# A change to a kernel

A Trainium2 kernel in raw Bass. Each change is traced through the code before it is run; then its result is given, and at the end why.

## The inputs

The reference program's inputs, by name, type and shape:

~~~text
x: float32 [3125, 256]
src: int32 [53125]
dst: int32 [53125]
L0_gnn_W: float32 [256, 256]
L0_gnn_b: float32 [256]
L0_gnn_alpha: float32 [1]
L0_mix_w_qkv: float32 [256, 768]
L0_mix_b_qkv: float32 [768]
L0_mix_kln_g: float32 [32]
L0_mix_kln_b: float32 [32]
L0_mix_vln_g: float32 [32]
L0_mix_vln_b: float32 [32]
L0_mix_w1: float32 [256, 256]
L0_mix_b1: float32 [256]
L0_mix_w2: float32 [256, 256]
L0_mix_b2: float32 [256]
L0_ffn_Wr: float32 [256, 8]
L0_ffn_br: float32 [8]
L0_ffn_W1: float32 [8, 256, 256]
L0_ffn_b1: float32 [8, 256]
L0_ffn_g1: float32 [8, 256]
L0_ffn_be1: float32 [8, 256]
L0_ffn_m1: float32 [8, 256]
L0_ffn_v1: float32 [8, 256]
L0_ffn_W2: float32 [8, 256, 256]
L0_ffn_b2: float32 [8, 256]
L0_ffn_g2: float32 [8, 256]
L0_ffn_be2: float32 [8, 256]
L0_ffn_m2: float32 [8, 256]
L0_ffn_v2: float32 [8, 256]
L0_ffn_Wo: float32 [8, 256, 256]
L0_ffn_bo: float32 [8, 256]
~~~

## The kernel

This version passes the check below. Parts that the changes do not touch are left out, as marked.

~~~python
import numpy as np
import concourse.bass as bass
from concourse import mybir
from contextlib import ExitStack
N, D, E = 3125, 256, 53125
P = 112
NT = 28
NP = P * NT
TG = 4
NG = NT // TG
GN = TG * P
LAST = N - (NT - 1) * P
EXP = 8
HC = 32
NH2 = 2 * D // HC
EP, EC, ECP = 125, 425, 432
CH = 24
# ... lines 18 to 26 stand in the diff
WS = WIN // 128
US = 8
SCALE = 2048.0
# ... lines 30 to 35 left out
def build(nc, x_d, edges_d, wffn_d, bn_d, wsm_d, col_d, row_d, bo_d, out_d):
    f32, f32r, f16, i32 = mybir.dt.float32, mybir.dt.float32r, mybir.dt.float16, mybir.dt.int32
    ACT = mybir.ActivationFunctionType
    ALU = mybir.AluOpType
    AX = mybir.AxisListType.X
    ds = bass.ds
    table_d = nc.dram_tensor("table_d", [NP, 2 * D], f16).ap()
    xc_d = nc.dram_tensor("xc_d", [NP, D], f32).ap()
    self_d = nc.dram_tensor("self_d", [NP, D], f32).ap()
    xnT_d = nc.dram_tensor("xnT_d", [NT, 128, 4 * P], f32).ap()
    cnt_d = nc.dram_tensor("cnt_d", [2, NP], f32).ap()
    ctx = ExitStack()
    with ctx:
        def sb(name, shape, dt, where=ctx):
            return where.enter_context(nc.sbuf_tensor(name, shape, dt))
# ... lines 51 to 53 left out
        win = sb("win", [128, NT, WS, 2], i32)
# ... lines 55 to 57 left out
        ident = sb("ident", [128, 128], f32)
        tbase = sb("tbase", [128, NT], f32)
# ... lines 60 to 63 left out
        bnsc = sb("bnsc", [128, 2, EXP, 2], f32)
        bnbi = sb("bnbi", [128, 2, EXP, 2], f32)
# ... lines 66 to 68 left out
        ro = sb("ro", [P, NT], f32)
# ... lines 70 to 78 stand in the diff
        ags = sb("ags", [P, TG, D], f32)
        pro = ExitStack()
        x_all = sb("x_all", [P, NT, D], f32, pro)
        edg = sb("edg", [EP, EC, 2], i32, pro)
# ... lines 83 to 85 left out
        xT = sb("xT", [128, XT, 2, 2, P], f32r, pro)
        sb("xT_rest", [128, 2 * (CA + CB) * CH - 2 * XT * 4 * P + 8], f16, pro)
        xn = sb("xn", [P, NT, D], f32, pro)
# ... lines 89 to 92 left out
        posn = sb("posn", [EP, EC], f32, pro)
        viol = sb("viol", [EP, EC], f32, pro)
        wsm = sb("wsm", [128, 2, SW], f32, pro)
        pro_small = dict(
            col=[128, 6], rowv=[128, RW], bn=[128, 2, 5, EXP, 2], bntmp=[128, 2, EXP, 2],
            nxt=[EP, 2], vs=[EP, 2], cnt_ab=[2 * CA, 2 * CB], cnt_t=[NT, 2, P], tot=[NT, 2], ltri=[NT, NT],
# ... lines 99 to 105 stand in the diff
        for k, s in pro_small.items():
            T[k] = sb("p_" + k, s, i32 if k == "nxt" else f32, pro)
# ... lines 108 to 111 left out
        def pair_buf(n):
            if n < TB_SLOTS:
# ... lines 114 to 119 stand in the diff
        fb_d = sb("fb_d", [EP, 1], f32, pro)
        fb_w = sb("fb_w", [EP, 3, NT], f32, pro)
# ... lines 122 to 152 left out
        h1 = sb("h1", [128, 2, 2, GN], f32r)
# ... lines 154 to 160 stand in the diff
        AGG = B[6]
        MP = B[7][:P, 0:D]
        MT = B[7][:, D:D + 2 * P]
        ML = B[7][:P, D + 2 * P:D + 2 * P + TG * EXP]
        S = {n: sem(n) for n in (
            "edges_in nxt_in x_in0 x_in1 x_in2 x_in3 wsm_in col_in row_in bn_in bo_in w_in0 w_in1 w_in2 w_in3 w_in4 w_in5 w_in6 w_in7 "
# ... lines 167 to 175 stand in the diff
            "g_ps g_act g_hi g_lo r_ps r_lg r_max r_sub r_exp r_sum w_ready xg_in bs_in0 bs_in1 row_added bs_used "
# ... lines 177 to 180 left out
        def after(eng, name, value):
            if not isinstance(value, int) or value > 0:
                eng.wait_ge(S[name], value + 1 if name in FROM_ONE else value)
        def settle(eng):
            eng.sem_inc(S["settled"], 1)
# ... lines 186 to 202 left out
        @block.sync
# ... lines 204 to 210 stand in the diff
            sp.dma_start(T["rowv"][:, :], row_d.to_broadcast([128, RW])).then_inc(S["row_in"], 16)
# ... lines 212 to 214 left out
            sp.wait_ge(S["consts"], 1)
# ... lines 216 to 221 stand in the diff
                             T["cnt_ab"][r:2 * CA:2, CB * r:CB * r + CB]).then_inc(S["cnt_out"], 16)
# ... lines 223 to 242 stand in the diff
                sp.dma_start(bs[:, k, 1, :], self_d[ds(t * P, P), :]).then_inc(S[f"bs_in{k}"], 16)
            def load_xg(q):
                settle(sp)
                sp.dma_start(xg[:, :, :, :, :].rearrange("p t h c n -> p t (h c n)").bitcast(f32),
                             xnT_d[ds(q * TG, TG), :, :].rearrange("t p n -> p t n")).then_inc(S["xg_in"], 16)
            sp.sem_inc(S["out_sent"], 1)
# ... lines 249 to 278 left out
        def _(pool):
            n = [0]
            def link(ins):
                n[0] += 1
                ins.then_inc(S["pool_link"], 1)
                pool.wait_ge(S["pool_link"], n[0])
# ... lines 285 to 311 left out
            pool.tensor_scalar(T["a1"][:, 2:3], T["rowv"][:P, R_A:R_A + 1], -1.0, -1.0, ALU.mult, ALU.add)
            link(pool.tensor_scalar(T["a1"][:, 1:2], T["rowv"][:P, R_A:R_A + 1], -1.0, 1.0, ALU.mult, ALU.add))
# ... lines 314 to 316 left out
            def gather_unit(t, u):
                for s in range(US):
                    pool.indirect_dma_start(
                        G[:, u, s, :], None, table_d,
# ... lines 321 to 327 stand in the diff
            for n_pair in range(NT // 2):
                pool.wait_ge(S["tb_ready"], n_pair + 1)
# ... lines 330 to 342 stand in the diff
                        .then_inc(S["fb_idx"], 1)
                    pool.wait_ge(S["fb_idx"], j + 1)
                    settle(pool)
                    pool.indirect_dma_start(fb_g[:, :], None, table_d,
                                            bass.IndirectOffsetOnAxis(ap=fb_e[:, 0:1], axis=0))\
                        .then_inc(S["fb_gath"], 16)
                pool.wait_ge(S["fb_scaled"], NT)
                pool.dma_start(self_d.rearrange("(t p) d -> p t d", p=P), x_all[:, :, :], accum_op=ALU.add)\
                    .then_inc(S["fb_add"], 16)
                pool.wait_ge(S["fb_add"], 16)
                pool.wait_ge(S["fb_neg"], 1)
                pool.dma_start(xc_d.rearrange("(t p) d -> p t d", p=P), x_all[:, :, :], accum_op=ALU.add)\
# ... lines 355 to 361 stand in the diff
            act.wait_ge(S["consts"], 2)
            for i in range(4):
                act.wait_ge(S["ln_var"], 7 * i + 7)
                act.activation(T["rstd"][:, 7 * i:7 * i + 7], T["mv"][:, 7 * i:7 * i + 7, 1], ACT.Sqrt,
                               bias=epsc[:P, :]).then_inc(S["ln_std"], 1)
                act.wait_ge(S["ln_ready"], i + 1)
                with act.Fori(7 * i, 7 * i + 7) as t:
                    act.activation(xn[:, ds(t, 1), :], x_all[:, ds(t, 1), :], ACT.Identity,
                                   bias=T["nmr"][:, ds(t, 1)], scale=T["rstd"][:, ds(t, 1)])\
# ... lines 371 to 384 left out
            act.wait_ge(S["dinv_sb"], 1)
# ... lines 386 to 388 left out
            act.activation(wkv[:, 0, :, :], wsm[:, :, O_KV:O_KV + 512], ACT.Copy).then_inc(S["wrest_hi"], 1)
# ... lines 390 to 446 stand in the diff
            act.sem_inc(S["pro_over"], 1)
            act.wait_ge(S["pro_over"], 3)
            act.wait_ge(S["fb_over"], 1)
            for k in range(XT):
                act.wait_ge(S[f"xT_out{k}"], 16 * (NT // XT))
# ... lines 452 to 482 left out
            def agg_high(q, t):
                after(act, "mp_ps", q * 8 + t if t else q * 8 - 4)
                act.wait_ge(S["mt_ps"], (mt_count(q, A_AT[t]) if t else a0_count(q)) + 1)
                act.activation(aT[:, 0, :, :], mt_of(q, t).rearrange("p (c n) -> p c n", c=2), ACT.Copy)\
                    .then_inc(S["mt_hi"], 1)
# ... lines 488 to 506 left out
            weights_high(0)
# ... lines 508 to 530 stand in the diff
                if prepare:
                    agg_high(q, 0)
# ... lines 533 to 575 left out
        def _(dve):
            n = [0]
            def link(ins):
                n[0] += 1
                ins.then_inc(S["dve_link"], 1)
                dve.wait_ge(S["dve_link"], n[0])
# ... lines 582 to 595 left out
            def one_hots(c, k):
                after(dve, "one_free", c - 1)
                for one, iota, m, i in ((oneA, iotaA, CA, 0), (oneB, iotaB, CB, 1)):
                    dve.tensor_tensor(one[:, k, :, :, :],
                                      iota[:, :, :].rearrange("p (o m) h -> p o m h", o=1)
# ... lines 601 to 607 stand in the diff
            dve.memset(ab_f[:, :, EC:ECP], -1.0)
            link(dve.tensor_copy(ab_f[:, :, 0:EC], ab_i[:, :, :]))
# ... lines 610 to 625 left out
            bnv = T["bn"]
            dve.tensor_scalar(T["bntmp"][:, :, :, :], bnv[:, :, 4, :, :], BN_EPS, None, ALU.add).then_inc(S["bn_v"], 1)
            with dve.Fori(2, NCH // 2 - 1) as i:
# ... lines 629 to 647 stand in the diff
                link(dve.reduce_sum(T["gm"][:, c, :], wv, axis=AX))
                link(dve.tensor_scalar(T["gm"][:, c, :], T["gm"][:, c, :], -1.0 / HC, None, ALU.mult))
                ins = dve.tensor_tensor(wv, wv, bc_in(T["gm"][:, c, :], HC), ALU.add)
# ... lines 651 to 663 left out
            link(dve.tensor_scalar(T["deg"][:, :], CNT[:P, 128:128 + NT], 1.0, None, ALU.add))
            dve.tensor_scalar(T["deg"][:, :], T["deg"][:, :], 1.0, None, ALU.max).then_inc(S["deg_sb"], 1)
# ... lines 666 to 677 left out
            def table_low(n):
                dve.wait_ge(S["xs_hi"], n + 1)
                buf = pair_buf(n)
                for m in range(2):
                    t = n * 2 + m
                    ins = dve.scalar_tensor_tensor(out=buf[:, m, 1, :], in0=xn[:, t, :], scalar=T["dS"][:, t:t + 1],
                                                   in1=buf[:, m, 0, :], op0=ALU.mult, op1=ALU.subtract)
# ... lines 685 to 690 stand in the diff
            dve.tensor_tensor(bkvs[32:33, :], T["bkv"][32:33, :], T["sq"][32:33, :], ALU.subtract)\
                .then_inc(S["wrest_lo"], 1)
# ... lines 693 to 735 stand in the diff
                    dve.wait_ge(S["dl_ready"], t + 1)
                after(dve, "unit_done", t * 2 + (half - 1))
                dve.tensor_tensor(oh[:, half, :, :], iota_rep[:, :, :], bc_out(dl[:, half * US:half * US + US], P),
                                  ALU.is_equal).then_inc(S["oh_ready"], 1)
            def agg_sum(t, dst):
                dve.wait_ge(S["alo_ready"], t + 1)
# ... lines 742 to 763 stand in the diff
                    .then_inc(S["wrest_lo"], 1)
            dve.wait_ge(S["kv_sum"], NT + 1)
# ... lines 766 to 777 left out
            for b in range(4):
                w = slice(32 * b, 32 * b + 32)
# ... lines 780 to 825 stand in the diff
                c = slice(128 * h, 128 * h + 128)
                dve.tensor_tensor(T["rT"][:, h, c], T["rT"][:, h, c], ident[:, :], ALU.add).then_inc(S["rT_sb"], 1)
# ... lines 828 to 854 left out
            def agg_own(q, t, src):
                if t == 0:
                    after(dve, "mt_ps", mt_count(q - 1, A_AT[3]) + 1)
                else:
                    dve.wait_ge(S["mt_ps"], (mt_count(q, A_AT[t - 1]) if t > 1 else a0_count(q)) + 1)
                dve.wait_ge(S[f"bs_in{t % 2}"], q * 64 + (t // 2 * 32 + 32))
                dve.wait_ge(S["agg_evac"], q * TG + (t + 2))
                dve.scalar_tensor_tensor(out=ag2[:, :], in0=bs[:, t % 2, 1, :], scalar=ro[:, ds(q * TG + t, 1)],
                                         in1=src, op0=ALU.mult, op1=ALU.add).then_inc(S["ag_ready"], 1)
                dve.tensor_tensor(bs[:, t % 2, 0, :], bs[:, t % 2, 0, :], brow[:, :], ALU.add)\
                    .then_inc(S["row_added"], 1)
            def agg_add(q, t):
                after(dve, "ag_ready", q * TG + t)
                agg_sum(q * TG + t, ag1[:, :])
                agg_own(q, t, ag1[:, :])
            def agg_cut(q, t):
                dve.wait_ge(S["mt_hi"], q * 8 + (t + 1))
                dve.tensor_tensor(aT[:, 1, :, :], mt_of(q, t).rearrange("p (c n) -> p c n", c=2),
                                  aT[:, 0, :, :].bitcast(f32), ALU.subtract).then_inc(S["mt_lo"], 1)
# ... lines 874 to 919 left out
            def add_expert(g, e):
                for t in range(TG):
# ... lines 922 to 930 left out
                    dve.scalar_tensor_tensor(out=acc[:, t, :], in0=YP[t], scalar=wn[:, t, e:e + 1],
                                             in1=xb[:, t, :] if e == 0 else acc[:, t, :],
                                             op0=ALU.mult, op1=ALU.add).then_inc(S["y_used"], 1)
            agg_own(0, 0, ags[:, 0, :])
            agg_cut(0, 0)
# ... lines 936 to 959 stand in the diff
# ... lines 960 to 1018 left out
        def _(pe):
# ... lines 1020 to 1040 left out
            pe.matmul(MSC[0:1, M_ST:M_ST + NT], T["tot"][:, 0:1], T["ltri"][:, :], start=True, stop=True)\
                .then_inc(S["start_ps"], 1)
            pe.wait_ge(S["stf_sb"], 1)
            pe.matmul(MSC[:, M_BC:M_BC + NT], ones[0:1, :], T["stf"][:, :], start=True, stop=True)
            pe.matmul(MSC[0:1, M_FL:M_FL + 1], T["vs"][:, 0:1], ones[:EP, 0:1], start=True, stop=False)
            pe.matmul(MSC[0:1, M_FL:M_FL + 1], T["tot"][:, 1:2], ones[:NT, 0:1], start=False, stop=True)\
# ... lines 1047 to 1086 stand in the diff
                if half == 0:
                    pe.wait_ge(S["agg_evac"], t + 1)
                for s in range(US):
# ... lines 1090 to 1121 stand in the diff
                pe.matmul(TRP[h][:, 0:D], T["kvs"][:, h, :], wsm[:, h, O_WQ:O_WQ + D], start=True, stop=True)
# ... lines 1123 to 1250 left out
            def bias(g, t, last):
                small_bank(mt_count(g, W_AT - last) + 1, g * 8 + (4 + t))
# ... lines 1253 to 1269 stand in the diff
                    agg_transpose(q, 0)
# ... lines 1271 to 1342 left out
~~~

## The check

Each version is built for the chip and then run in the instruction-level simulator with its race detector on. The run must end, and the outputs must be finite and agree with the reference within bounds. A version can fail by a data race, a semaphore race, a deadlock, NaN or inf, wrong values, a read of memory that it has not written, or a refusal by the build. The simulator fills memory that was never written with NaN and refuses most reads of bytes that still belong to an earlier tile.

## Change 1, to the kernel above

~~~diff
--- before.py
+++ after.py
@@ -18,9 +18,11 @@
 NCH = ECP // CH
 CA, CB = NP // 64, 64
 WIN = 2048
-KV_PEEL, KV_BODY, KV_LOOP = 4, 8, 2
-KV_REST = KV_PEEL + KV_BODY * KV_LOOP
-UNIT_TURNS = (2, 6)
+UNIT_TURNS = {3: (0, 0), 7: (0, 1), 10: (1, 0), 14: (1, 1), 17: (2, 0), 20: (2, 1), 24: (3, 0)}
+HOT_TURNS = {1: (0, 0), 2: (0, 1), 5: (1, 0), 9: (1, 1), 12: (2, 0), 16: (2, 1), 19: (3, 0), 22: (3, 1)}
+EVAC_TURNS = {9: 0, 16: 1, 22: 2}
+CHECK_TURN = 16
+KVB = 3
 XT = 4
 TB_SLOTS = 7
 CONSTS = 16
@@ -70,9 +72,6 @@
         br_b = sb("br_b", [P, EXP], f32)
         epsc = sb("epsc", [128, 1], f32)
         flag = sb("flag", [1, 1], i32)
-        starts = sb("starts", [1, NT], i32)
-        stbc = sb("stbc", [128, NT], f32)
-        iotaP = sb("iotaP", [128, P], f32)
         alo = sb("alo", [P, D], f32)
         apl = sb("apl", [P, 1], f32)
         brow = sb("brow", [P, D], f32)
@@ -99,7 +98,7 @@
             ones=[128, 128], stf=[1, NT], deg=[P, NT], dinv=[P, NT], dS=[P, NT],
             bst=[P, 7, 6], mv=[P, NT, 2], rstd=[P, NT], nmr=[P, NT], a1=[P, 3],
             gm=[128, 2, NH2], gb=[33, NH2], bkv=[33, 512], one33=[33, P],
-            vsum=[P, D], sq=[P, 512], s2=[P, 2, NH2], kvn=[P, 2, 514], xc=[P, 2, D],
+            vsum=[P, D], sq=[P, 512], s2=[P, 2, 2, NH2], kvn=[P, KVB, 514],
             kvs=[128, 2, 128], kvt=[128, 2, 2, 128], rT=[128, 2, D], rb=[128, 2],
         )
         T = {}
@@ -114,6 +113,9 @@
                 return tb16[:, n, :, :, :]
             i = 2 * (n - TB_SLOTS)
             return G[:P, i // US, i % US:i % US + 2, :].rearrange("p m (h d) -> p m h d", h=2)
+        starts = sb("starts", [1, NT], i32, pro)
+        stbc = sb("stbc", [128, NT], f32, pro)
+        iotaP = sb("iotaP", [128, P], f32, pro)
         fb_e = sb("fb_e", [EP, 2], i32, pro)
         fb_g = sb("fb_g", [EP, 2 * D], f16, pro)
         fb_o = sb("fb_o", [EP, P], f16, pro)
@@ -154,7 +156,7 @@
         h2 = sb("h2", [128, 2, 2, GN], f32r)
         B = [ctx.enter_context(nc.psum_tensor(f"bank{i}", [128, 512], f32)) for i in range(8)]
         TRP = [B[0], B[1]]
-        KVP = [B[2], B[3]]
+        KVP = [B[2], B[3], B[5]]
         KA, KS, CNT, MSC = B[4], B[5], B[6], B[7]
         H1P, H2P = [B[0], B[1]], [B[2], B[3]]
         YP = [B[4][:P, 0:D], B[4][:P, D:2 * D], B[5][:P, 0:D], B[5][:P, D:2 * D]]
@@ -167,9 +169,9 @@
             "settled consts pool_link dve_link dve_loop_link "
             "ln_var ln_std ln_ready xn_ready one_ready one_free cnt_ps cnt_sb cnt_out cnt_in tot_sb cntT_ps "
             "start_ps starts_sb stf_sb flag_ps flag_sb deg_sb deg_sqrt dinv_sb xc_out "
-            "xs_hi tb_ready tb_out own_out win_in "
+            "xs_hi tb_ready tb_out own_out win_in0 win_in1 win_in2 win_in3 "
             "wkv_ready wrest_hi wrest_lo w_hi w_lo bn_v bn_sd bn_ready rT_ps rT_sb wm_ps wm_hi wm_lo pro_over "
-            "xc_ready tr_ps xT_hi xT_lo xT_out0 xT_out1 xT_out2 xT_out3 kv_ps sq_ready s2_ready sd_ready kn_ready v_added kv_sum kvs_sb "
+            "tr_ps xT_hi xT_lo xT_out0 xT_out1 xT_out2 xT_out3 kv_ps sq_ready s2_ready sd_ready kn_ready v_added kv_sum kvs_sb "
             "fb_zero fb_link fb_wt fb_idx fb_gath fb_oh fb_mm fb_sum fb_res fb_scaled fb_add fb_neg fb_over "
             "gath0 gath1 dl_ready unit_done oh_ready agg_evac alo_ready ag_ready "
             "mt_ps mt_hi mt_lo mp_ps mp_free st_ready var_ready std_ready rs_ready nmr_ready xn2_ready "
@@ -204,7 +206,8 @@
         def _(sp):
             e3 = edges_d.rearrange("(p j) two -> p j two", p=EP)
             xv = x_d.rearrange("(t p) d -> p t d", p=P)
-            sp.dma_start(edg[:, :, :], e3).then_inc(S["edges_in"], 16)
+            for r in (slice(0, 120), slice(120, EP)):
+                sp.dma_start(edg[r, :, :], e3[r, :, :]).then_inc(S["edges_in"], 16)
             for i in range(4):
                 sp.dma_start(x_all[:, 7 * i:7 * i + 7, :], xv[:, 7 * i:7 * i + 7, :]).then_inc(S[f"x_in{i}"], 16)
             sp.dma_start(T["nxt"][0:EP - 1, :], e3[1:EP, 0, :]).then_inc(S["nxt_in"], 16)
@@ -216,6 +219,13 @@
             for t in range(TG):
                 sp.dma_start(bo4[EXP * t:EXP * t + EXP, t, :], bo_d).then_inc(S["bo_in"], 16)
             sp.dma_start(wst[:, :, :, :], wffn_d[:, 0, :, :, :]).then_inc(S["w_in0"], 16)
+            for i in range(4):
+                sp.wait_ge(S["xn_ready"], 7 * i + 7)
+                sp.dma_start(self_d.rearrange("(t p) d -> p t d", p=P)[:, 7 * i:7 * i + 7, :],
+                             xn[:, 7 * i:7 * i + 7, :]).then_inc(S["own_out"], 16)
+                if i == 0:
+                    sp.dma_start(xc_d.rearrange("(a b) d -> a (b d)", a=64),
+                                 x_d.rearrange("(a b) d -> a (b d)", a=64)).then_inc(S["xc_out"], 16)
             sp.wait_ge(S["cnt_sb"], 1)
             for r in range(2):
                 sp.dma_start(cnt_d[r, :].rearrange("(a b) -> a b", b=CB),
@@ -223,20 +233,20 @@
             sp.wait_ge(S["cnt_out"], 32)
             sp.dma_start(T["cnt_t"][:, :, :], cnt_d.rearrange("r (t p) -> t r p", p=P)).then_inc(S["cnt_in"], 16)
             ef = edges_d.rearrange("e two -> (e two)")
+            def load_window(t):
+                after(sp, f"win_in{t % 4}", t // 4 * 16)
+                v = sp.value_load(starts[0:1, t:t + 1], min_val=0, max_val=E - WIN)
+                sp.dma_start(win[:, t, :, :].rearrange("p s two -> p (s two)"),
+                             ef[ds(v * 2, 2 * WIN)].rearrange("(p k) -> p k", p=128)).then_inc(S[f"win_in{t % 4}"], 16)
             sp.wait_ge(S["starts_sb"], 1)
-            with sp.Fori(0, NT) as t:
-                v = sp.value_load(starts[0:1, ds(t, 1)], min_val=0, max_val=E - WIN)
-                sp.dma_start(win[:, ds(t, 1), :, :].rearrange("p o s two -> p o (s two)"),
-                             ef[ds(v * 2, 2 * WIN)].rearrange("(p o k) -> p o k", p=128, o=1))\
-                    .then_inc(S["win_in"], 16)
-                sp.wait_ge(S["win_in"], (t + 1) * 16)
-                settle(sp)
-            for i in range(4):
-                sp.wait_ge(S["xn_ready"], 7 * i + 7)
-                sp.dma_start(self_d.rearrange("(t p) d -> p t d", p=P)[:, 7 * i:7 * i + 7, :],
-                             xn[:, 7 * i:7 * i + 7, :]).then_inc(S["own_out"], 16)
-            sp.dma_start(xc_d.rearrange("(a b) d -> a (b d)", a=64), x_d.rearrange("(a b) d -> a (b d)", a=64))\
-                .then_inc(S["xc_out"], 16)
+            for t in range(4):
+                load_window(t)
+            for t in range(NT):
+                sp.wait_ge(S["xT_lo"], t + 1)
+                sp.dma_start(xnT_d[t, :, :], xT[:, t % XT, :, :, :].rearrange("p h c n -> p (h c n)").bitcast(f32))\
+                    .then_inc(S[f"xT_out{t % XT}"], 16)
+                if t + 4 < NT:
+                    load_window(t + 4)
             def load_base(t, k):
                 settle(sp)
                 sp.dma_start(bs[:, k, 0, :], xc_d[ds(t * P, P), :]).then_inc(S[f"bs_in{k}"], 16)
@@ -321,7 +331,7 @@
                         bass.IndirectOffsetOnAxis(ap=win[:, t, u * US + s, 0:1], axis=0),
                     ).then_inc(S[f"gath{u}"], 16)
             def tile_gathers(t):
-                pool.wait_ge(S["win_in"], (t + 1) * 16)
+                pool.wait_ge(S[f"win_in{t % 4}"], (t // 4 + 1) * 16)
                 for u in range(2):
                     after(pool, "unit_done", t * 2 - 1 + u)
                     gather_unit(t, u)
@@ -330,13 +340,13 @@
                 pool.dma_start(table_d[n_pair * (2 * P):(n_pair + 1) * (2 * P), :].rearrange("(m p) d -> p m d", p=P),
                                pair_buf(n_pair).rearrange("p m h d -> p m (h d)")).then_inc(S["tb_out"], 16)
             pool.wait_ge(S["tb_out"], 16 * (NT // 2))
-            for t in range(TG):
+            for t in range(2):
                 tile_gathers(t)
-            pool.wait_ge(S["own_out"], 16 * 4)
-            pool.wait_ge(S["xc_out"], 16)
             pool.wait_ge(S["flag_sb"], 1)
             needed = pool.value_load(flag[0:1, 0:1], min_val=0, max_val=1)
             with pool.If(needed > 0):
+                pool.wait_ge(S["own_out"], 16 * 4)
+                pool.wait_ge(S["xc_out"], 16)
                 with pool.Fori(0, EC) as j:
                     pool.wait_ge(S["fb_mm"], j * NT + 1)
                     pool.tensor_copy(fb_e[:, :], edg[:, ds(j, 1), :].rearrange("p o two -> p (o two)"))\
@@ -355,7 +365,7 @@
                     .then_inc(S["fb_add"], 16)
                 pool.wait_ge(S["fb_add"], 32)
             pool.sem_inc(S["fb_over"], 1)
-            for t in range(TG, NT):
+            for t in range(2, NT):
                 tile_gathers(t)
         @block.scalar
         def _(act):
@@ -390,57 +400,37 @@
             act.activation(T["sq"][0:33, :].bitcast(f32r), T["bkv"][:, :], ACT.Copy).then_inc(S["wrest_hi"], 1)
             act.activation(bkvs[0:32, :], T["bkv"][0:32, :], ACT.Copy).then_inc(S["wrest_hi"], 1)
             act.activation(onesr[:, :], T["one33"][:, :], ACT.Copy).then_inc(S["wrest_hi"], 1)
-            def kv_copy(t, k):
-                after(act, "tr_ps", t - 1)
-                act.activation(T["xc"][:, k % 2:k % 2 + 1, :], xn[:, ds(t, 1), :], ACT.Copy).then_inc(S["xc_ready"], 1)
-            def kv_high(t, k, i):
+            def kv_high(t):
                 act.wait_ge(S["tr_ps"], t + 1)
                 after(act, "kv_ps", t - (XT - 1))
-                after(act, f"xT_out{k}", i * 16)
-                act.activation(xT[:, k, 0, :, :], TRP[k % 2][:, 0:2 * P].rearrange("p (c n) -> p c n", c=2), ACT.Copy)\
+                after(act, f"xT_out{t % XT}", t // XT * 16)
+                act.activation(xT[:, t % XT, 0, :, :], TRP[t % 2][:, 0:2 * P].rearrange("p (c n) -> p c n", c=2), ACT.Copy)\
                     .then_inc(S["xT_hi"], 1)
-            def kv_square(t, k):
+            def kv_square(t):
                 act.wait_ge(S["kv_ps"], t + 1)
                 after(act, "s2_ready", t)
-                act.activation(T["sq"][:, :], KVP[k % 2][:P, :], ACT.Square).then_inc(S["sq_ready"], 1)
-                act.wait_ge(S["xT_lo"], t + 1)
-                act.dma_start(xnT_d[ds(t, 1), :, :].rearrange("o p n -> p o n"),
-                              xT[:, k, :, :, :].rearrange("p (o h) c n -> p o (h c n)", o=1).bitcast(f32))\
-                    .then_inc(S[f"xT_out{k}"], 16)
+                act.activation(T["sq"][:, :], KVP[t % KVB][:P, :], ACT.Square).then_inc(S["sq_ready"], 1)
             def kv_deviation(t):
                 act.wait_ge(S["s2_ready"], t + 1)
-                after(act, "kn_ready", t)
-                act.activation(T["s2"][:, 1, :], T["s2"][:, 0, :], ACT.Sqrt, bias=epsc[:P, :], scale=1.0 / HC)\
-                    .then_inc(S["sd_ready"], 1)
-            def kv_turn(t, k, i):
-                const = isinstance(t, int)
-                if not const or 2 <= t < NT + 2:
-                    kv_deviation(t - 2)
-                if not const or t + 1 < NT:
-                    kv_copy(t + 1, (k + 1) % XT)
-                if not const or t < NT:
-                    kv_high(t, k, i)
-                if not const or 1 <= t < NT + 1:
-                    kv_square(t - 1, (k - 1) % XT)
+                after(act, "kn_ready", t - 1)
+                act.activation(T["s2"][:, t % 2, 1, :], T["s2"][:, t % 2, 0, :], ACT.Sqrt, bias=epsc[:P, :],
+                               scale=1.0 / HC).then_inc(S["sd_ready"], 1)
             def agg_low(t):
                 act.wait_ge(S["unit_done"], t * 2 + 2)
                 act.wait_ge(S["agg_evac"], t + 1)
                 act.activation(alo[:, :], AGG[:P, D:2 * D], ACT.Copy, scale=rd[:, ds(t, 1)])\
                     .then_inc(S["alo_ready"], 1)
-            kv_copy(0, 0)
-            for t in range(KV_PEEL):
-                kv_turn(t, t % XT, t // XT)
-            with act.Fori(0, KV_LOOP) as j:
-                for m in range(KV_BODY):
-                    kv_turn(j * KV_BODY + (KV_PEEL + m), (KV_PEEL + m) % XT, j * (KV_BODY // XT) + (KV_PEEL + m) // XT)
-                agg_low(j)
-            for t in range(KV_REST, NT + 2):
-                kv_turn(t, t % XT, t // XT)
-                if t == KV_REST + KV_BODY - 1:
-                    agg_low(KV_LOOP)
+            for t in range(NT + 2):
+                if t < NT:
+                    kv_high(t)
+                if t >= 2:
+                    kv_deviation(t - 2)
+                if t in EVAC_TURNS:
+                    agg_low(EVAC_TURNS[t])
+                if 1 <= t <= NT:
+                    kv_square(t - 1)
             for w, o, m in ((wgT, O_WT, D), (w2s, O_W2, D), (wrs, O_WR, EXP)):
                 act.activation(w[:, 0, :, :], wsm[:, :, o:o + m], ACT.Copy).then_inc(S["wrest_hi"], 1)
-            agg_low(KV_LOOP + 1)
             act.wait_ge(S["wm_ps"], 1)
             for c in range(2):
                 act.activation(wms[:, 0, c, :], KVP[c][:, 0:D], ACT.Copy).then_inc(S["wm_hi"], 1)
@@ -508,23 +498,25 @@
             agg_high(0, 0)
             mlp(0)
             for t in range(TG):
-                if t < TG - 1:
+                if t < 2:
                     agg_high(0, t + 1)
                 deviation(0, t)
                 norm(0, t)
+                if t == 2:
+                    agg_low(TG - 1)
+                    agg_high(0, 3)
                 load_weights(t + 3)
                 for e in ((), (1,), (2,), (3, 4))[t]:
                     weights_high(e)
             load_weights(7)
             for t in range(TG):
                 x2_high(0, t)
-                if t == 0:
-                    agg_low(TG)
             weights_high(5)
             weights_high(6)
             expert_relu(0, 0, 0)
             expert_high(0, 0, 0)
             softmax(0)
+            agg_low(TG)
             weights_high(7)
             def group(g, prepare, ahead):
                 q = g + 1
@@ -601,7 +593,7 @@
                                       .to_broadcast([EP, CH // 2, m, 2]),
                                       ab_f[:, i, ds(c * CH, CH)].rearrange("p (j o h) -> p j o h", o=1, h=2)
                                       .to_broadcast([EP, CH // 2, m, 2]), ALU.is_equal).then_inc(S["one_ready"], 1)
-            dve.wait_ge(S["edges_in"], 16)
+            dve.wait_ge(S["edges_in"], 32)
             dst = edg[:, :, 1]
             dve.tensor_scalar(ab_i[:, 0, :], dst, 6, None, ALU.logical_shift_right)
             link(dve.tensor_scalar(ab_i[:, 1, :], dst, 63, None, ALU.bitwise_and))
@@ -629,19 +621,6 @@
                 one_hots(i * 2 + 1, 1)
                 one_hots(i * 2 + 2, 0)
             one_hots(NCH - 1, 1)
-            dve.wait_ge(S["nxt_in"], 16)
-            link(dve.memset(viol[:, :], 0.0))
-            dve.tensor_tensor(viol[:, 0:EC - 1], edg[:, 0:EC - 1, 1], edg[:, 1:EC, 1], ALU.is_gt)
-            link(dve.tensor_tensor(viol[0:EP - 1, EC - 1:EC], edg[0:EP - 1, EC - 1, 1:2], T["nxt"][0:EP - 1, 1:2],
-                                   ALU.is_gt))
-            link(dve.reduce_sum(T["vs"][:, 0:1], viol[:, :], axis=AX))
-            dve.wait_ge(S["bn_sd"], 1)
-            link(dve.reciprocal(T["bntmp"][:, :, :, :], T["bntmp"][:, :, :, :]))
-            link(dve.tensor_tensor(bnsc[:, :, :, :], T["bntmp"][:, :, :, :], bnv[:, :, 1, :, :], ALU.mult))
-            link(dve.tensor_tensor(T["bntmp"][:, :, :, :], bnv[:, :, 0, :, :], bnv[:, :, 3, :, :], ALU.subtract))
-            link(dve.tensor_tensor(T["bntmp"][:, :, :, :], T["bntmp"][:, :, :, :], bnsc[:, :, :, :], ALU.mult))
-            dve.tensor_tensor(bnbi[:, :, :, :], T["bntmp"][:, :, :, :], bnv[:, :, 2, :, :], ALU.add)\
-                .then_inc(S["bn_ready"], 1)
             dve.wait_ge(S["wsm_in"], 16)
             for c in range(2):
                 wv = wsm[:, c, O_KV:O_KV + 512].rearrange("p (h d) -> p h d", d=HC)
@@ -685,6 +664,12 @@
                 ins.then_inc(S["tb_ready"], 1)
             for pair in range(NT // 2):
                 table_low(pair)
+            dve.wait_ge(S["nxt_in"], 16)
+            link(dve.memset(viol[:, :], 0.0))
+            dve.tensor_tensor(viol[:, 0:EC - 1], edg[:, 0:EC - 1, 1], edg[:, 1:EC, 1], ALU.is_gt)
+            link(dve.tensor_tensor(viol[0:EP - 1, EC - 1:EC], edg[0:EP - 1, EC - 1, 1:2], T["nxt"][0:EP - 1, 1:2],
+                                   ALU.is_gt))
+            link(dve.reduce_sum(T["vs"][:, 0:1], viol[:, :], axis=AX))
             dve.wait_ge(S["wrest_hi"], 4)
             dve.tensor_tensor(wkv[:, 1, :, :], wsm[:, :, O_KV:O_KV + 512], wkv[:, 0, :, :].bitcast(f32), ALU.subtract)\
                 .then_inc(S["wrest_lo"], 1)
@@ -693,43 +678,37 @@
             dve.wait_ge(S["flag_ps"], 1)
             dve.tensor_copy(stbc[:, :], MSC[:, M_BC:M_BC + NT])
             dve.tensor_scalar(flag[:, :], MSC[0:1, M_FL:M_FL + 1], 0.5, None, ALU.is_gt).then_inc(S["flag_sb"], 1)
-            def kv_low(t, k):
+            def kv_low(t):
+                k = t % XT
                 dve.wait_ge(S["xT_hi"], t + 1)
                 dve.tensor_tensor(xT[:, k, 1, :, :], TRP[k % 2][:, 0:2 * P].rearrange("p (c n) -> p c n", c=2),
                                   xT[:, k, 0, :, :].bitcast(f32), ALU.subtract).then_inc(S["xT_lo"], 1)
             def kv_squares(t):
                 dve.wait_ge(S["sq_ready"], t + 1)
-                dve.reduce_sum(T["s2"][:, 0, :], T["sq"][:, :].rearrange("p (h d) -> p h d", d=HC), axis=AX)\
+                after(dve, "sd_ready", t - 1)
+                dve.reduce_sum(T["s2"][:, t % 2, 0, :], T["sq"][:, :].rearrange("p (h d) -> p h d", d=HC), axis=AX)\
                     .then_inc(S["s2_ready"], 1)
-            def kv_norm(t, k):
+            def kv_norm(t):
                 dve.wait_ge(S["sd_ready"], t + 1)
-                dve.reciprocal(T["s2"][:, 1, :], T["s2"][:, 1, :]).then_inc(S["dve_loop_link"], 1)
-                after(dve, "kv_sum", t - 1)
-                after(dve, "v_added", t - 1)
+                dve.reciprocal(T["s2"][:, t % 2, 1, :], T["s2"][:, t % 2, 1, :]).then_inc(S["dve_loop_link"], 1)
+                after(dve, "kv_sum", t - (KVB - 1))
+                after(dve, "v_added", t - (KVB - 1))
                 dve.wait_ge(S["dve_loop_link"], t + 1)
-                dve.tensor_tensor(T["kvn"][:, k % 2, :].rearrange("p (a m) -> p a m", a=2)[:, :, 0:D]
+                dve.tensor_tensor(T["kvn"][:, t % KVB, :].rearrange("p (a m) -> p a m", a=2)[:, :, 0:D]
                                   .rearrange("p a (h d) -> p a h d", d=HC),
-                                  KVP[k % 2][:P, :].rearrange("p (a h d) -> p a h d", a=2, d=HC),
-                                  T["s2"][:, 1, :].rearrange("p (a h o) -> p a h o", a=2, o=1)
+                                  KVP[t % KVB][:P, :].rearrange("p (a h d) -> p a h d", a=2, d=HC),
+                                  T["s2"][:, t % 2, 1, :].rearrange("p (a h o) -> p a h o", a=2, o=1)
                                   .to_broadcast([P, 2, NH2 // 2, HC]), ALU.mult).then_inc(S["kn_ready"], 1)
-            def v_add(t, k, rows=P):
+            def v_add(t):
+                rows = LAST if t == NT - 1 else P
                 dve.wait_ge(S["kn_ready"], t + 1)
                 after(dve, "v_added", t)
-                dve.tensor_tensor(T["vsum"][:rows, :], T["vsum"][:rows, :], T["kvn"][:rows, k % 2, D + 1:2 * D + 1], ALU.add)\
-                    .then_inc(S["v_added"], 1)
-            def kv_turn(t, k):
-                const = isinstance(t, int)
-                if not const or 2 <= t < NT + 2:
-                    kv_norm(t - 2, k)
-                if not const or t < NT:
-                    kv_low(t, k)
-                if not const or 1 <= t < NT + 1:
-                    kv_squares(t - 1)
-                if not const or 2 <= t < NT + 2:
-                    v_add(t - 2, k, LAST if const and t - 2 == NT - 1 else P)
+                dve.tensor_tensor(T["vsum"][:rows, :], T["vsum"][:rows, :], T["kvn"][:rows, t % KVB, D + 1:2 * D + 1],
+                                  ALU.add).then_inc(S["v_added"], 1)
             def one_hot(t, half):
                 if half == 0:
-                    dve.wait_ge(S["win_in"], t * 16 + 16)
+                    if isinstance(t, int):
+                        dve.wait_ge(S[f"win_in{t % 4}"], (t // 4 + 1) * 16)
                     after(dve, "oh_ready", t * 2)
                     dve.tensor_scalar(dl[:, :], win[:, ds(t, 1), :, 1].rearrange("p o s -> p (o s)"),
                                       tbase[:, ds(t, 1)], None, ALU.subtract).then_inc(S["dl_ready"], 1)
@@ -742,22 +721,60 @@
                 dve.scalar_tensor_tensor(out=dst, in0=AGG[:P, 0:D], scalar=rd[:, ds(t, 1)], in1=alo[:, :],
                                          op0=ALU.mult, op1=ALU.add).then_inc(S["agg_evac"], 1)
             dve.sem_inc(S["agg_evac"], 1)
-            one_hot(0, 0)
-            one_hot(0, 1)
-            for t in range(KV_PEEL):
-                kv_turn(t, t % XT)
-            with dve.Fori(0, KV_LOOP) as j:
-                for m in range(KV_BODY):
-                    kv_turn(j * KV_BODY + (KV_PEEL + m), (KV_PEEL + m) % XT)
-                    if m in UNIT_TURNS:
-                        one_hot(j + 1, UNIT_TURNS.index(m))
-                agg_sum(j, ags[:, ds(j, 1), :].rearrange("p o d -> p (o d)"))
-            for t in range(KV_REST, NT + 2):
-                kv_turn(t, t % XT)
-                if t - KV_REST in UNIT_TURNS:
-                    one_hot(KV_LOOP + 1, UNIT_TURNS.index(t - KV_REST))
-                if t == KV_REST + KV_BODY - 1:
-                    agg_sum(KV_LOOP, ags[:, KV_LOOP, :])
+            def check_flag():
+                dve.wait_ge(S["flag_sb"], 1)
+                needed = dve.value_load(flag[0:1, 0:1], min_val=0, max_val=1)
+                with dve.If(needed > 0):
+                    dve.wait_ge(S["xn_ready"], NT)
+                    dve.memset(x_all[:, :, :], 0.0).then_inc(S["fb_zero"], 1)
+                    dve.wait_ge(S["fb_zero"], 1)
+                    with dve.Fori(0, EC) as j:
+                        off, ins_, wt = fb_w[:, 0, :], fb_w[:, 1, :], fb_w[:, 2, :]
+                        dve.tensor_copy(fb_d[:, :], edg[:, ds(j, 1), 1]).then_inc(S["fb_link"], 1)
+                        dve.tensor_scalar(wt, stbc[:EP, :], posn[:, ds(j, 1)], 0.0, ALU.subtract, ALU.is_le)
+                        dve.tensor_scalar(ins_, stbc[:EP, :], posn[:, ds(j, 1)], float(-WIN), ALU.subtract, ALU.is_gt)\
+                            .then_inc(S["fb_link"], 1)
+                        dve.wait_ge(S["fb_link"], j * 3 + 2)
+                        dve.tensor_scalar(off, tbase[:EP, :], fb_d[:, 0:1], -1.0, ALU.subtract, ALU.mult)
+                        dve.tensor_tensor(ins_, ins_, wt, ALU.mult).then_inc(S["fb_link"], 1)
+                        dve.wait_ge(S["fb_link"], j * 3 + 3)
+                        dve.tensor_scalar(wt, ins_, -1.0, 1.0, ALU.mult, ALU.add).then_inc(S["fb_wt"], 1)
+                        dve.wait_ge(S["fb_wt"], j + 1)
+                        settle(dve)
+                        with dve.Fori(0, NT) as t:
+                            q = j * NT + t
+                            dve.tensor_scalar(fb_o[:, :], iotaP[:EP, :], fb_w[:, 0, ds(t, 1)], fb_w[:, 2, ds(t, 1)],
+                                              ALU.is_equal, ALU.mult).then_inc(S["fb_oh"], 1)
+                            for half in range(2):
+                                if half == 0:
+                                    dve.wait_ge(S["fb_mm"], q + 2)
+                                else:
+                                    dve.wait_ge(S["fb_sum"], q + 1)
+                                xs = x_all[:, ds(t, 1), :].rearrange("p o d -> p (o d)")
+                                dve.tensor_tensor(xs, xs, CNT[:P, half * D:half * D + D], ALU.add)\
+                                    .then_inc(S["fb_sum" if half == 0 else "fb_res"], 1)
+                            dve.wait_ge(S["fb_res"], q + 1)
+                    with dve.Fori(0, NT) as t:
+                        dve.tensor_scalar(x_all[:, ds(t, 1), :], x_all[:, ds(t, 1), :], T["deg"][:, ds(t, 1)], 1.0 / SCALE,
+                                          ALU.mult, ALU.mult).then_inc(S["fb_scaled"], 1)
+                    dve.wait_ge(S["fb_add"], 16)
+                    dve.tensor_scalar(x_all[:, :, :], x_all[:, :, :], T["a1"][:, 2:3], None, ALU.mult)\
+                        .then_inc(S["fb_neg"], 1)
+            for t in range(NT + 3):
+                if 2 <= t < NT + 2:
+                    kv_squares(t - 2)
+                if t < NT:
+                    kv_low(t)
+                if t >= 3:
+                    v_add(t - 3)
+                if t in HOT_TURNS:
+                    one_hot(*HOT_TURNS[t])
+                if t in EVAC_TURNS:
+                    agg_sum(EVAC_TURNS[t], ags[:, EVAC_TURNS[t], :])
+                if 2 <= t < NT + 2:
+                    kv_norm(t - 2)
+                if t == CHECK_TURN:
+                    check_flag()
             dve.wait_ge(S["wrest_hi"], 7)
             for w, o, m in ((wgT, O_WT, D), (w2s, O_W2, D), (wrs, O_WR, EXP)):
                 dve.tensor_tensor(w[:, 1, :, :], wsm[:, :, o:o + m], w[:, 0, :, :].bitcast(f32), ALU.subtract)\
@@ -780,46 +797,13 @@
                 ins = dve.tensor_tensor(T["kvs"][w, :, w], T["kvt"][w, 0, :, w], T["kvt"][w, 1, :, w], ALU.add)
             ins.then_inc(S["kvs_sb"], 1)
             one_hot(TG, 0)
-            one_hot(TG, 1)
-            agg_sum(KV_LOOP + 1, ags[:, KV_LOOP + 1, :])
-            dve.wait_ge(S["flag_sb"], 1)
-            needed = dve.value_load(flag[0:1, 0:1], min_val=0, max_val=1)
-            with dve.If(needed > 0):
-                dve.wait_ge(S["xn_ready"], NT)
-                dve.memset(x_all[:, :, :], 0.0).then_inc(S["fb_zero"], 1)
-                dve.wait_ge(S["fb_zero"], 1)
-                with dve.Fori(0, EC) as j:
-                    off, ins_, wt = fb_w[:, 0, :], fb_w[:, 1, :], fb_w[:, 2, :]
-                    dve.tensor_copy(fb_d[:, :], edg[:, ds(j, 1), 1]).then_inc(S["fb_link"], 1)
-                    dve.tensor_scalar(wt, stbc[:EP, :], posn[:, ds(j, 1)], 0.0, ALU.subtract, ALU.is_le)
-                    dve.tensor_scalar(ins_, stbc[:EP, :], posn[:, ds(j, 1)], float(-WIN), ALU.subtract, ALU.is_gt)\
-                        .then_inc(S["fb_link"], 1)
-                    dve.wait_ge(S["fb_link"], j * 3 + 2)
-                    dve.tensor_scalar(off, tbase[:EP, :], fb_d[:, 0:1], -1.0, ALU.subtract, ALU.mult)
-                    dve.tensor_tensor(ins_, ins_, wt, ALU.mult).then_inc(S["fb_link"], 1)
-                    dve.wait_ge(S["fb_link"], j * 3 + 3)
-                    dve.tensor_scalar(wt, ins_, -1.0, 1.0, ALU.mult, ALU.add).then_inc(S["fb_wt"], 1)
-                    dve.wait_ge(S["fb_wt"], j + 1)
-                    settle(dve)
-                    with dve.Fori(0, NT) as t:
-                        q = j * NT + t
-                        dve.tensor_scalar(fb_o[:, :], iotaP[:EP, :], fb_w[:, 0, ds(t, 1)], fb_w[:, 2, ds(t, 1)],
-                                          ALU.is_equal, ALU.mult).then_inc(S["fb_oh"], 1)
-                        for half in range(2):
-                            if half == 0:
-                                dve.wait_ge(S["fb_mm"], q + 2)
-                            else:
-                                dve.wait_ge(S["fb_sum"], q + 1)
-                            xs = x_all[:, ds(t, 1), :].rearrange("p o d -> p (o d)")
-                            dve.tensor_tensor(xs, xs, CNT[:P, half * D:half * D + D], ALU.add)\
-                                .then_inc(S["fb_sum" if half == 0 else "fb_res"], 1)
-                        dve.wait_ge(S["fb_res"], q + 1)
-                with dve.Fori(0, NT) as t:
-                    dve.tensor_scalar(x_all[:, ds(t, 1), :], x_all[:, ds(t, 1), :], T["deg"][:, ds(t, 1)], 1.0 / SCALE,
-                                      ALU.mult, ALU.mult).then_inc(S["fb_scaled"], 1)
-                dve.wait_ge(S["fb_add"], 16)
-                dve.tensor_scalar(x_all[:, :, :], x_all[:, :, :], T["a1"][:, 2:3], None, ALU.mult)\
-                    .then_inc(S["fb_neg"], 1)
+            dve.wait_ge(S["bn_sd"], 1)
+            link(dve.reciprocal(T["bntmp"][:, :, :, :], T["bntmp"][:, :, :, :]))
+            link(dve.tensor_tensor(bnsc[:, :, :, :], T["bntmp"][:, :, :, :], bnv[:, :, 1, :, :], ALU.mult))
+            link(dve.tensor_tensor(T["bntmp"][:, :, :, :], bnv[:, :, 0, :, :], bnv[:, :, 3, :, :], ALU.subtract))
+            link(dve.tensor_tensor(T["bntmp"][:, :, :, :], T["bntmp"][:, :, :, :], bnsc[:, :, :, :], ALU.mult))
+            dve.tensor_tensor(bnbi[:, :, :, :], T["bntmp"][:, :, :, :], bnv[:, :, 2, :, :], ALU.add)\
+                .then_inc(S["bn_ready"], 1)
             dve.wait_ge(S["rT_ps"], 1)
             for h in range(2):
                 link(dve.tensor_copy(T["rT"][:, h, :], TRP[h][:, 0:D]))
@@ -936,24 +920,30 @@
             weights_low(0)
             mlp(0)
             for t in range(TG):
-                if t < TG - 1:
+                if t < 2:
                     agg_own(0, t + 1, ags[:, t + 1, :])
                 residual(0, t)
-                if t < TG - 1:
+                if t < 2:
                     agg_cut(0, t + 1)
                 scales(0, t)
+                if t == 2:
+                    agg_sum(TG - 1, ags[:, TG - 1, :])
+                    agg_own(0, 3, ags[:, 3, :])
+                    agg_cut(0, 3)
+                    one_hot(TG, 1)
                 for e in ((), (), (1,), (2, 3))[t]:
                     weights_low(e)
             for t in range(TG):
                 x2_cut(0, t)
-                if t == 0:
-                    agg_add(1, 0)
-                    one_hot(TG + 1, 0)
             weights_low(4)
             weights_low(5)
             cut_low("l1", 0, 0)
             softmax(0)
             router_weights(0)
+            for k in range(4):
+                dve.wait_ge(S[f"win_in{k}"], NT // 4 * 16)
+            agg_add(1, 0)
+            one_hot(TG + 1, 0)
             weights_low(6)
             weights_low(7)
             def group(g, prepare, ahead):
@@ -1047,40 +1037,32 @@
                 .then_inc(S["flag_ps"], 1)
             pe.matmul(KA[:, :], fb_z[:, 0:128], fb_z[:, :], start=True, stop=False, skip_group_check=True)
             pe.wait_ge(S["wrest_lo"], 2)
-            def kv_transpose(t, k):
-                pe.wait_ge(S["xc_ready"], t + 1)
+            def kv_transpose(t):
+                pe.wait_ge(S["xn_ready"], t + 1)
                 after(pe, "xT_lo", t - 1)
                 for c in range(2):
-                    ins = pe.transpose(TRP[k % 2][:, c * P:c * P + P], T["xc"][:, k % 2, 128 * c:128 * c + 128],
-                                       ident[:P, :P])
+                    ins = pe.transpose(TRP[t % 2][:, c * P:c * P + P], xn[:, t, 128 * c:128 * c + 128], ident[:P, :P])
                 ins.then_inc(S["tr_ps"], 1)
-            def kv_project(t, k):
+            def kv_project(t):
+                k = t % XT
                 pe.wait_ge(S["xT_lo"], t + 1)
-                after(pe, "kn_ready", t - 1)
-                out = KVP[k % 2][:P, :]
+                after(pe, "kn_ready", t - (KVB - 1))
+                out = KVP[t % KVB][:P, :]
                 pe.matmul(out, onesr[:, :], bkvs[:, :], start=True, stop=False)
                 for c in range(2):
                     pe.matmul(out, xT[:, k, 0, c, :], wkv[:, 0, c, :], start=False, stop=False)
                     pe.matmul(out, xT[:, k, 0, c, :], wkv[:, 1, c, :], start=False, stop=False)
                     ins = pe.matmul(out, xT[:, k, 1, c, :], wkv[:, 0, c, :], start=False, stop=c == 1)
                 ins.then_inc(S["kv_ps"], 1)
-            def kv_sum(t, k, rows=P, last=False):
+            def kv_sum(t):
                 pe.wait_ge(S["kn_ready"], t + 1)
-                kvn = T["kvn"]
+                kvn, k, last = T["kvn"], t % KVB, t == NT - 1
+                rows = LAST if last else P
                 for h in range(2):
-                    ins = pe.matmul(KA[:, 129 * h:129 * h + 129], kvn[:rows, k % 2, 128 * h:128 * h + 128],
-                                    kvn[:rows, k % 2, D + 129 * h:D + 129 * h + 129], start=False, stop=last,
+                    ins = pe.matmul(KA[:, 129 * h:129 * h + 129], kvn[:rows, k, 128 * h:128 * h + 128],
+                                    kvn[:rows, k, D + 129 * h:D + 129 * h + 129], start=False, stop=last,
                                     skip_group_check=True)
                 ins.then_inc(S["kv_sum"], 1)
-            def kv_turn(t, k):
-                const = isinstance(t, int)
-                if not const or t < NT:
-                    kv_transpose(t, k)
-                if not const or 1 <= t <= NT:
-                    kv_project(t - 1, (k - 1) % XT)
-                if not const or t >= 3:
-                    last = const and t - 3 == NT - 1
-                    kv_sum(t - 3, (k - 3) % XT, LAST if last else P, last)
             def agg(t, half):
                 pe.wait_ge(S[f"gath{half}"], (t + 1) * (US * 16))
                 pe.wait_ge(S["oh_ready"], t * 2 + (half + 1))
@@ -1090,32 +1072,32 @@
                     ins = pe.matmul(AGG[:P, :], oh[:, half, :, s], G[:, half, s, :],
                                     start=half == 0 and s == 0, stop=half == 1 and s == US - 1)
                 ins.then_inc(S["unit_done"], 1)
-            for t in range(KV_PEEL):
-                kv_turn(t, t % XT)
-            with pe.Fori(0, KV_LOOP) as j:
-                for m in range(KV_BODY):
-                    kv_turn(j * KV_BODY + (KV_PEEL + m), (KV_PEEL + m) % XT)
-                    if m in UNIT_TURNS:
-                        agg(j, UNIT_TURNS.index(m))
-            for t in range(KV_REST, NT + 3):
-                kv_turn(t, t % XT)
-                if t - KV_REST in UNIT_TURNS:
-                    agg(KV_LOOP, UNIT_TURNS.index(t - KV_REST))
+            def check_flag():
+                pe.wait_ge(S["flag_sb"], 1)
+                needed = pe.value_load(flag[0:1, 0:1], min_val=0, max_val=1)
+                with pe.If(needed > 0):
+                    pe.wait_ge(S["agg_evac"], 3)
+                    pe.sem_inc(S["fb_mm"], 1)
+                    with pe.Fori(0, EC) as j:
+                        pe.wait_ge(S["fb_gath"], (j + 1) * 16)
+                        settle(pe)
+                        with pe.Fori(0, NT) as t:
+                            pe.wait_ge(S["fb_oh"], j * NT + (t + 1))
+                            pe.matmul(CNT[:P, :], fb_o[:, :], fb_g[:, :], start=True, stop=True).then_inc(S["fb_mm"], 1)
+            kv_transpose(0)
+            for t in range(NT + 3):
+                if 1 <= t <= NT:
+                    kv_project(t - 1)
+                if t + 1 < NT:
+                    kv_transpose(t + 1)
+                if t >= 3:
+                    kv_sum(t - 3)
+                if t in UNIT_TURNS:
+                    agg(*UNIT_TURNS[t])
+                if t == CHECK_TURN:
+                    check_flag()
             pe.wait_ge(S["v_added"], NT)
             pe.matmul(KS[:, 0:D], ones[:P, :], T["vsum"][:, :], start=True, stop=True).then_inc(S["kv_sum"], 1)
-            agg(KV_LOOP + 1, 0)
-            agg(KV_LOOP + 1, 1)
-            pe.wait_ge(S["flag_sb"], 1)
-            needed = pe.value_load(flag[0:1, 0:1], min_val=0, max_val=1)
-            with pe.If(needed > 0):
-                pe.wait_ge(S["agg_evac"], TG + 1)
-                pe.sem_inc(S["fb_mm"], 1)
-                with pe.Fori(0, EC) as j:
-                    pe.wait_ge(S["fb_gath"], (j + 1) * 16)
-                    settle(pe)
-                    with pe.Fori(0, NT) as t:
-                        pe.wait_ge(S["fb_oh"], j * NT + (t + 1))
-                        pe.matmul(CNT[:P, :], fb_o[:, :], fb_g[:, :], start=True, stop=True).then_inc(S["fb_mm"], 1)
             pe.wait_ge(S["kvs_sb"], 1)
             pe.wait_ge(S["col_in"], 16)
             for h in range(2):
@@ -1253,17 +1235,19 @@
                 pe.matmul(MP, wT[:, :], bo4[:, t, :], start=True, stop=True).then_inc(S["mp_ps"], 1)
             agg_transpose(0, 0)
             mlp(0)
-            agg(TG, 0)
             for t in range(TG):
                 project(0, t)
+                if t == 1:
+                    agg(TG - 1, 1)
                 if t < TG - 1:
                     agg_transpose(0, t + 1)
-                if t == 0:
-                    agg(TG, 1)
             for t in range(TG):
                 x2_transpose(0, t)
+                if t == 0:
+                    agg(TG, 0)
             layer1(0, 0)
             route(0)
+            agg(TG, 1)
             def group(g, prepare, ahead):
                 q, last = g + 1, int(not prepare)
                 if prepare:
~~~

### Trace

1. Hunks in order.
- Constants: turn tables `UNIT_TURNS`, `HOT_TURNS`, `EVAC_TURNS`, `CHECK_TURN`, and `KVB = 3`.
- Buffers: `starts`, `stbc`, `iotaP` move to `pro`; `xc` goes, `s2` doubles, `kvn` gets three slots.
- Banks: `KVP` gains `B[5]`, which is also `KS`.
- Semaphores: `win_in` becomes `win_in0..3`; `xc_ready` goes.
- SP: edges load in two DMAs; `own_out` and `xc_out` come before the `cnt_sb` wait; window loads mix with `xnT_d` stores.
- Pool: two tiles precede the flag; the `own_out`/`xc_out` waits move inside the If.
- ACT, DVE and PE: unrolled turns; `viol`/`vs` move behind `table_low`; the batch-norm chain moves late; the flag check comes at turn 16.
- First MLP: tile 3's second unit and tile 4's units are re-placed.

2. Space. `xc` frees 2*256*4 = 2048 B; `kvn` adds 514*4 = 2056 B; `s2` adds 2*16*4 = 128 B. The three moved buffers only change stack, 112+112+448 B. Growth in `pro` is small, so no sum is needed.

3. Edges: slices of 120 and 5 rows, each adding 16. DVE now waits `edges_in` 32, which is the full count. Other waiters on it, if any, are left out. Closed for the printed waiter.

4. Windows. `load_window(4)` waits `win_in0` 16 before its own DMA, so at most one DMA per semaphore is in flight; Pool waits `(t // 4 + 1) * 16`, e.g. 32 for t=4. The last, t=27, is issued after `xT_lo` 24 and ends `win_in3` at 112. DVE waits 112 on all four before the register-indexed group loop. The Trainium skill's DMA page asks for one semaphore per in-flight slot, and this keeps it. Closed.

5. KV pipeline. Does three-slot `KVP` get overwritten early? `kv_project(3)` takes slot 0 and waits `kn_ready` 3-2 = 1, so `kv_norm(0)` has read it; ACT's square precedes that through `sq_ready`, `s2_ready`, `sd_ready`. `kv_norm(3)` waits `kv_sum` 1 and `v_added` 1 before refilling `kvn` slot 0. `s2` slot 0 at t=2: `kv_squares` waits `sd_ready` 1, and `kv_deviation(2)` waits `kn_ready` 1. xT slot 0 at t=4 waits `kv_ps` 1 and `xT_out0` 16. `KS` in `B[5]` is written after `v_added` 28, and the last slot-2 projection, t=26, is consumed by then. The setting of the ones columns of the third `kvn` slot is left out.

6. Do the turns deadlock? At turn 14, PE `project(13)` needs `xT_lo` 14, from DVE turn 13, and `kn_ready` 11, from `kv_norm(10)` in DVE turn 12. ACT turn 14 takes `high(14)`, deviation 12, square 13; DVE squares 12 in the same turn, which needs ACT's square of turn 13. The tail ends with square 27 at turn 28, norm 27 at 29, `v_add(27)` and `kv_sum(27)` at 30. No cycle.

7. Aggregation turns. `agg(0,0)` in PE turn 3 needs the one-hot of DVE turn 1. `one_hot(1,0)` in turn 5 waits `unit_done` 1. `agg(1,0)` in turn 10 waits `agg_evac` 2, from evacuation 0 in turn 9. `agg(2,0)` in turn 17 waits 3, from turn 16; `agg(3,0)` in turn 24 waits 4, from turn 22. PE's flag branch waits `agg_evac` 3, which DVE reaches before its own check. Closed.

8. First MLP. PE `agg(3,1)` follows `project(0,1)`; ACT `agg_low(3)` follows `norm(0,2)`; DVE `agg_sum(3)` follows `scales(0,2)` and makes `agg_evac` 5. Then `agg_own(0,3)`, PE's transpose, ACT's `agg_high(0,3)` and DVE's `agg_cut(0,3)` chain in order. `agg(4,0)` needs `oh_ready` 9 and `agg_evac` 5; both exist. `agg(4,1)` needs `oh_ready` 10, made at DVE t==2. No cycle shows.

9. The moved `vs`. The new writer is `link(dve.reduce_sum(T["vs"][:, 0:1], viol[:, :], axis=AX))`, after the whole `for pair in range(NT // 2): table_low(pair)`. The reader is PE's `pe.matmul(MSC[0:1, M_FL:M_FL + 1], T["vs"][:, 0:1], ones[:EP, 0:1], ...)`. What orders them? Directly ahead of the reader PE has `pe.wait_ge(S["stf_sb"], 1)` and the broadcast matmul, then the `vs` matmul, with no other wait.

10. Can `stf_sb` come after the new writer? The DVE lines after `vs` are contiguous: `wait_ge(S["wrest_hi"], 4)`, the `wkv` subtraction with `wrest_lo`, the `bkvs` subtraction with `wrest_lo`, then `dve.wait_ge(S["flag_ps"], 1)`. None increments `stf_sb`. `flag_ps` is produced by the `vs` matmul group itself, so a DVE `stf_sb` after that wait would be a deadlock. A DVE increment therefore lies in the omitted lines before `table_low`, ahead of `vs`.

11. Could another engine carry the order? `link` increments only `dve_link`, which DVE waits on itself. The first other DVE signals after `vs` are the two on `wrest_lo`; PE's printed `wait_ge(S["wrest_lo"], 2)` stands after the flag matmul. An omitted producer of `stf_sb` that waits on `wrest_lo` would be needed, and nothing printed suggests one. In the old order `vs` preceded the elided start computation, so `stf_sb` covered it; the move breaks that. PE can read `vs` while DVE is still in `table_low`, and DVE writes it later with nothing between. The value may be unwritten NaN; `is_gt` 0.5 on it would probably yield flag 0, so the clearest symptom is the unordered pair.

12. Second place: the waits on `own_out` 64 and `xc_out` 16 now run only under `needed > 0`. Formerly `fb_over` implied that self_d and xc_d had landed and xn had been read. ACT's end-of-prologue waits are `pro_over` 3, `fb_over` 1 and the `xT_out`s; `load_base` reads `xc_d` and `self_d` after only a `settle`. The Trainium skill's DMA page says two DMAs through the same engine or queue are not ordered without waiting on the first's completion semaphore. SP's lines before its first `load_base` call are left out and may wait directly, so this is possible, not certain.

13. SP now waits `xn_ready` 28 before sending counts. If DVE's layer-norm statistics preceded the count-dependent lines, no cycle arises; those lines are left out, and ACT's printed layer norm comes before `dinv_sb`. The late batch-norm chain waits `bn_sd`, and its result goes to persistent buffers. Nothing found.

14. Weighing: the pipeline and aggregation counts hold. The strongest fault is `T["vs"]`, read by PE behind only `stf_sb` and written by DVE after the table work; the lost `own_out`/`xc_out` ordering is a second, same-class risk. The forecast is a data race; an early NaN read is the nearest alternative, and an omitted wait the only way out.

Verdict before the run: it fails with a data race (chance of passing: 24 in 100).

### Result

The version read memory that it had not written, or went out of bounds.

~~~text
RuntimeError: Attempt to read data for sbuf tensor p_vs (id: 49) accessed memory that's uninitialized
~~~

## Trying a fix

Steps 9 to 11 found it: `p_vs` is `T["vs"]`, read by the flag matmul behind `stf_sb`, before its moved `reduce_sum`. The read needs a later DVE signal; `wrest_lo` 2 is one PE already awaits. Step 12's lost `own_out`/`xc_out` ordering is mended before `fb_over` too.

~~~diff
--- before.py
+++ after.py
@@ -365,4 +365,6 @@
                     .then_inc(S["fb_add"], 16)
                 pool.wait_ge(S["fb_add"], 32)
+            pool.wait_ge(S["own_out"], 16 * 4)
+            pool.wait_ge(S["xc_out"], 16)
             pool.sem_inc(S["fb_over"], 1)
             for t in range(2, NT):
@@ -1033,9 +1035,9 @@
             pe.wait_ge(S["stf_sb"], 1)
             pe.matmul(MSC[:, M_BC:M_BC + NT], ones[0:1, :], T["stf"][:, :], start=True, stop=True)
+            pe.wait_ge(S["wrest_lo"], 2)
             pe.matmul(MSC[0:1, M_FL:M_FL + 1], T["vs"][:, 0:1], ones[:EP, 0:1], start=True, stop=False)
             pe.matmul(MSC[0:1, M_FL:M_FL + 1], T["tot"][:, 1:2], ones[:NT, 0:1], start=False, stop=True)\
                 .then_inc(S["flag_ps"], 1)
             pe.matmul(KA[:, :], fb_z[:, 0:128], fb_z[:, :], start=True, stop=False, skip_group_check=True)
-            pe.wait_ge(S["wrest_lo"], 2)
             def kv_transpose(t):
                 pe.wait_ge(S["xn_ready"], t + 1)
~~~

Both `wrest_lo` increments follow the `link` on the `vs` reduction, and DVE makes them before waiting for `flag_ps`, so the moved wait orders the read without a printed cycle. The restored Pool waits make `fb_over` cover the SP stores on either branch. No semaphore or buffer is added. The main risk is a fault hidden so far, such as unset ones columns in the third `kvn` slot, whose initialisation is left out. Passing is somewhat more likely than not. Chance of passing: 66 in 100.

The patched version passed the check.

The run confirms the order for `T["vs"]`; the patched version was not run on a chip. The moved wait cures the fault; moving the flag matmuls below it would do the same. The Pool waits were not tested alone: calling them a mend guesses at left-out SP lines. They add order, and give up part of the change: gathers from tile 2 on wait for both stores even when the fallback is skipped.

## Why change 1 failed

The deciding rule comes from the code and the Trainium skill's overview: engines run in parallel and synchronize only through semaphores. A chip could be harmed too: nothing keeps the matmul from taking stale bytes, so `flag`, which chooses the fallback, could be wrong either way (not run). Before the change `vs` was reduced early in DVE's program; the exact increment that covered it there is left out.

The trace in hindsight. Steps 9 to 11 reached the real fault; step 14 chose the wrong class. Step 11 said: "`is_gt` 0.5 on it would probably yield flag 0, so the clearest symptom is the unordered pair". That followed NaN past the read, but the simulator stops at the read of unwritten memory. `vs` has no printed writer before the `reduce_sum`, and `table_low` for 14 pairs stands between, so the refusal of an unwritten read was the likelier forecast.

Step 12's second place, the `own_out` and `xc_out` waits moved under the If, was shown to be a fault by no run. The patched version waits for both on either branch, so its pass does not tell whether the left-out SP lines already ordered those stores. Step 10 holds.

To carry over. When a producer is moved later on its engine, check that a wait ahead of its reader, direct or through a chain of other waits, still needs an increment ordered after it; if the buffer has no earlier writer and the reader can come first, expect an uninitialized-read refusal before a race report.
